# A change to a kernel

A Trainium2 kernel in Tile. Each change is traced through the code before it is run; then its result is given, and at the end why.

## The kernel

This version passes the check below. Parts that the changes do not touch are left out, as marked.

~~~python
from contextlib import ExitStack
import concourse.bass as bass
import concourse.tile as tile
from concourse import mybir
from concourse._compat import with_exitstack
F32 = mybir.dt.float32
I32 = mybir.dt.int32
AF = mybir.ActivationFunctionType
ALU = mybir.AluOpType
AX = mybir.AxisListType
PSUM = bass.MemoryType.PSUM
DRAM = bass.MemoryType.DRAM
C = 128
H = W = 56
RP = 59
XL = 62 * RP + 6
# ... lines 17 to 19 left out
E = 8
FF = 512
DD = 64
KF = 29
NPIX = H * W
P8 = 8
NB = H // P8
NP = NB * NB
NCB = NB + 1
PK = P8 * (P8 + 6)
# ... lines 30 to 35 stand in the diff
    at = INT0 + h0 * RP
    return ap[:, at : at + nh * RP].rearrange("p (h w) -> p h w", w=RP)[:, :, 0:W]
def rowbc(ap, n):
    return ap.rearrange("(o c) -> o c", o=1).broadcast_to([n, ap.shape[0]])
@with_exitstack
def conv_seq_kernel(ctx: ExitStack, tc: tile.TileContext, t: dict, out: bass.AP, dbg: dict):
    nc = tc.nc
    NI = t["xp"].shape[0]
    HI = NI // 2
    J = HI * NP
    cap = int(1.25 * (NI * NPIX) / E)
    NSLOT = E * cap
    assert NI % 4 == 0 and cap % 4 == 0
    const = ctx.enter_context(tc.tile_pool(name="const", bufs=1))
    route = ctx.enter_context(tc.tile_pool(name="route", bufs=1))
    route2 = ctx.enter_context(tc.tile_pool(name="route2", bufs=1))
    dram = ctx.enter_context(tc.tile_pool(name="dram", bufs=1, space=DRAM))
    banks = tc.tile_pool(name="psum", bufs=8, space=PSUM)
    psum = banks.__enter__()
    def bank(name):
        return psum.tile([128, 512], F32, tag="bank", name=name)
    def load(pool, name, shape, src, eng=None):
        s = pool.tile(shape, F32, name=name, tag=name)
        (eng or nc.sync).dma_start(out=s, in_=src)
        return s
    ident = load(const, "ident", [128, 128], t["ident"])
    ones = const.tile([128, 128], F32, name="ones")
    nc.vector.memset(ones, 1.0)
    eps6 = const.tile([128, 1], F32, name="eps6")
# ... lines 65 to 77 stand in the diff
    ) as a4, tc.tile_pool(
        name="a5", bufs=5
    ) as a5:
        dwbB = load(a1, "dwbB", [128, C], rowbc(t["dw_bias"], 128))
        gB = load(a1, "gB", [128, C], rowbc(t["ln_gamma"], 128))
        gC = load(a1, "gC", [C, 1], t["ln_gamma"].rearrange("(c o) -> c o", o=1))
# ... lines 84 to 89 left out
        def conv(g, c0, y):
# ... lines 91 to 95 left out
            for c4 in range(0, CB, CX):
# ... lines 97 to 102 left out
                ps = bank("psa")
# ... lines 104 to 120 left out
        def block(g, y, lg, t0, n):
# ... lines 122 to 124 left out
            made = {}
# ... lines 126 to 154 left out
            def across():
                made["yT"] = []
                for i0 in range(0, n, 4):
                    ni = min(4, n - i0)
                    pt = bank("pyt")
# ... lines 160 to 211 left out
        def choose(g, lg):
            cut = slice(g * TG, (g + 1) * TG)
# ... lines 214 to 216 left out
            for r in range(2):
                top = a2.tile([128, TG], F32, name=f"top{r}", tag=f"top{r}")
                first = firsts[r][:, cut]
# ... lines 220 to 253 left out
        def plan(g, y):
            end = g + 1 == HI // 2
            lg = a2.tile([128, TG, E], F32, name="lg")
            at = {}
# ... lines 258 to 264 left out
        behind = {}
        for g in range(HI // 2):
# ... lines 267 to 274 left out
            behind = plan(g, y)
        for k in sorted(behind):
            for phase in behind[k]:
                phase()
    banks.__exit__(None, None, None)
    psum_c = tc.tile_pool(name="psum_c", bufs=6, space=PSUM)
    psum = psum_c.__enter__()
    psum_r = tc.tile_pool(name="psum_r", bufs=2, space=PSUM)
# ... lines 283 to 303 stand in the diff
        W2f = c1.tile([C, E, FF], F32, name="W2")
        W2 = W2f.rearrange("p e (k c) -> p e k c", c=C)
        for e in range(E):
            nc.sync.dma_start(out=W2[:, e], in_=t["W2"][e].rearrange("(k p) c -> p k c", p=C))
        b1t = load(c1, "b1t", [C, E, FF // C], t["b1"].rearrange("(e k) p -> p e k", e=E))
        b2t = load(c1, "b2t", [128, E * C], rowbc(t["b2"].rearrange("e c -> (e c)"), 128))
# ... lines 310 to 317 left out
        def shift():
            pb = rbank("pb1")
            for e in range(E):
                for f in range(FF // C):
                    k = e * (FF // C) + f
                    nc.tensor.matmul(
                        pb[:, k : k + 1], lhsT=W1[:, e, f * C : (f + 1) * C], rhs=bC, start=True, stop=True
                    )
            bv = b1t.rearrange("p e f -> p (e f)")
            nc.vector.tensor_tensor(out=bv, in0=bv, in1=pb[:, : E * FF // C], op=ALU.add)
# ... lines 328 to 365 stand in the diff
                    accum_out=part[:, e - e0 : e - e0 + 1],
                )
            def settle(k):
                step = 2.0 ** -k
                nc.vector.tensor_scalar(
                    out=trial, in0=bank_["n"][:, :n], scalar1=float(cap), scalar2=step, op0=ALU.is_ge, op1=ALU.mult
                )
                nc.vector.tensor_tensor(out=thr[:, es], in0=thr[:, es], in1=trial, op=ALU.add)
            def begin(k):
                if k == 1:
                    nc.vector.memset(thr[:, es], 0.5)
                else:
                    settle(k - 1)
                nc.vector.tensor_scalar(
                    out=trial, in0=thr[:, es], scalar1=2.0 ** -k, scalar2=None, op0=ALU.add
                )
# ... lines 382 to 388 stand in the diff
                    steps.append(lambda i=i: count(ALU.is_ge, trial[:, i : i + 1], e0 + i))
                steps.append(total)
            def greater(i):
                if i == 0:
                    settle(24)
# ... lines 394 to 410 stand in the diff
            trial = b1.tile([128, 1], F32, name="trial0")
            less = b1.tile([128, 2], F32, name="less0")
            met = b1.tile([128, 3], F32, name="met0")
            num = b1.tile([128, 1], F32, name="num0")
            for k in range(22, -1, -2):
                q = float(1 << k)
                nc.vector.tensor_scalar(
                    out=less, in0=offs[:, k // 2, :], scalar1=lo, scalar2=None, op0=ALU.subtract
                )
                nc.vector.tensor_scalar(out=trial, in0=lo, scalar1=q, scalar2=None, op0=ALU.add)
                for i in range(2):
                    sign = b1.tile([128, J], I16, name="sign", tag="sign")
# ... lines 423 to 433 stand in the diff
                    out=met, in0=pn[:, :3], scalar=1.0, in1=caps, op0=ALU.mult, op1=ALU.is_ge, accum_out=num
                )
                nc.vector.scalar_tensor_tensor(
                    out=lo, in0=num, scalar=q, in1=lo, op0=ALU.mult, op1=ALU.add
                )
# ... lines 439 to 453 stand in the diff
        nc.gpsimd.memset(caps[:, 1:3], float(2 * cap - 128 * J))
        offs = b1.tile([128, 12, 2], F32, name="offs")
# ... lines 456 to 586 stand in the diff
                a, b = v[k % 2], v[1 - k % 2]
                d = 1 << k
                bit = bits[:, k] if late_gates else bit_
                nc.vector.tensor_single_scalar(bit, a, d, op=ALU.bitwise_and)
                nc.vector.tensor_scalar(out=bit, in0=bit, scalar1=0.0, scalar2=None, op0=ALU.is_gt)
                nc.vector.tensor_tensor(out=mv, in0=a, in1=bit, op=ALU.mult)
# ... lines 593 to 597 left out
                    carry(k)
            def carry(k):
                d = 1 << k
                bit = bits[:, k] if late_gates else bit_
# ... lines 602 to 614 stand in the diff
                    nc.vector.memset(val[:, WV:], 0.0)
                nc.vector.tensor_scalar(
                    out=hot, in0=blocks, scalar1=start[:, 3:4], scalar2=None, op0=ALU.is_equal
# ... lines 618 to 636 left out
            if late_gates:
                steps += into
                after = [gating] + [lambda k=k: carry(k) for k in range(nbit)] + with_
            else:
                steps += into + with_
                after = []
            def slots(r, s):
                if r == 0:
# ... lines 645 to 656 stand in the diff
            xT = c2.tile([C, 512], F32, name="xT")
# ... lines 658 to 669 stand in the diff
        def spans(ns):
            full = ns // 128
            return ([(128, slice(0, full))] if full else []) + (
                [(ns % 128, slice(full, full + 1))] if ns % 128 else []
            )
        def expert(e, c0, gates, ns, xT, tick, before):
            hT = c2.tile([C, FF // C, 512], F32, name="hT")
            for f in range(FF // C):
                ph = bank("ph")
# ... lines 679 to 711 left out
            def after():
# ... lines 713 to 717 left out
                for n, q in spans(ns):
                    at = row0 + q.start * 128
                    nc.sync.dma_start(
                        out=yf[at : at + (q.stop - q.start) * n, :].rearrange("(q p) c -> p q c", p=n),
                        in_=yo[:n, q],
# ... lines 723 to 778 stand in the diff
        for s in steps:
            s()
        chunks = list(range(0, NC, 4))
        now = fetch(ids, 0)
        begun = made["x"]
        with tc.issue_after(made[0, "i"].ins):
# ... lines 785 to 789 left out
        left = lambda: None
        pairs = {0: (1, 1), 1: (2, 2), 2: (4, 2), 3: (6, 2)}
        for e in range(E):
            todo = late
            if e + 1 < E:
                todo = todo + [lambda e=e: scale(e + 1)]
            if e in pairs:
                todo = todo + search(*pairs[e])
            if e == E - 1:
# ... lines 799 to 805 stand in the diff
                todo = todo + steps
            slots_ = len(chunks) * 4 - 6
            state = [0, 0]
            def tick():
                state[0] += 1
                with tc.issue_after(begun.ins):
                    while state[1] < len(todo) and state[1] * slots_ < state[0] * len(todo):
                        todo[state[1]]()
                        state[1] += 1
            for i, c0 in enumerate(chunks):
                if i + 1 < len(chunks):
# ... lines 817 to 837 stand in the diff
    psum1 = ctx.enter_context(tc.tile_pool(name="psum_g", bufs=1, space=PSUM))
    bC = load(d1, "beta", [C, 1], t["ln_beta"].rearrange("(c o) -> c o", o=1))
    eps5 = d1.tile([128, 1], F32, name="eps5")
    nc.vector.memset(eps5, 1.0e-5)
    def batchnorm(name):
        p = load(d1, name, [128, 5], t[name])
# ... lines 844 to 856 left out
    g2b = load(d1, "g2b", [128, 1], t["cg2_b"])
    gsc, gbi = batchnorm("cgbn")
    tau = load(d1, "tau", [128, 1], t["tau"])
    neg = load(d1, "neg", [128, 128], t["neg"])
    meanw = load(d1, "meanw", [128, 128], t["meanw"])
    rw = load(d1, "rw", [2 * W, 4 * KF], t["rw"])
# ... lines 863 to 915 stand in the diff
            nm = min(4, NB - m0)
            pt = bank("pxs")
            pv = pt[:, : nm * 128].rearrange("p (q m s) -> p q m s", m=nm, s=P8)
            for m in range(nm):
                nc.tensor.transpose(pv[:, :, m, :], xs[:, m0 + m, :], ident)
            for i in range(2):
                px = interior(xps[i], rb * P8, P8)[:, :, m0 * P8 : (m0 + nm) * P8]
# ... lines 923 to 930 stand in the diff
        def taps(pf, g, k0):
            for k in range(k0, k0 + 3):
                o = ((k // 3) * 3 + 8 * g) * RP + (k % 3) * 3
                for i in range(2):
                    step["pe"] = nc.tensor.matmul(
# ... lines 936 to 940 left out
                    )
            if k0 == 6:
                nc.scalar.activation(
# ... lines 944 to 951 stand in the diff
                place(pr * NB + g + 1, xps)
                yield NB * 64
            pf = psumf.tile([128, 512], F32, name="pf")
            for k0 in (0, 3, 6):
                taps(pf, g, k0)
# ... lines 957 to 961 left out
    def transform(src, n, m, by, to, copy, more=None):
        M = by.shape[1]
        def turn(i0):
            ni = min(4, n - i0)
            pt = bank("pt")
# ... lines 967 to 987 left out
        for bank_ in turned:
            yield product(*bank_)
    def back(pr, xps, feat):
# ... lines 991 to 1055 left out
        def attended(g):
            root = bank("root")
            nc.scalar.activation(root[:, : 8 * W], feat[:, 8 * g * W : 8 * (g + 1) * W], AF.Sqrt)
            for i in range(2):
                oa = ring.tile([128, 8 * W], F32, name="oa", tag="o")
                ov = oa[:DD].rearrange("p (h w) -> p h w", w=W)
                rv = root[i * DD : (i + 1) * DD, : 8 * W].rearrange("p (h w) -> p h w", w=W)
# ... lines 1063 to 1069 left out
        for q, k0 in enumerate(starts):
# ... lines 1071 to 1086 left out
        for q, k0 in enumerate(starts):
# ... lines 1088 to 1126 left out
        yield from transform(
            lambda j: T4[:, bass.DynSlice(j, 4 * KF, step=NT)], NT, 4 * KF, iw,
            lambda j, n: (j, n), absolute,
        )
    MAIN = 2 * (NT * (64 + 4 * KF) + KF * (64 + 4 * KF)) + NT * 128 + NB * 16 * W + 2 * -(-KF // 4) * 2 * KF
# ... lines 1132 to 1156 stand in the diff
            made += max(w, 0)
            goal = max(0, made - LEAD) * FRONT // (MAIN - LEAD)
            if w < 0:
                goal = max(goal, fed - w * 3 * 8 * W)
            worked(max(w, 0))
# ... lines 1162 to 1169 left out
        this = then
def constants(np):
# ... lines 1172 to 1177 left out
    R = np.concatenate([cos, sin], 1)
# ... lines 1179 to 1181 left out
    rw = np.kron(eye, R)
    both = np.array([[[1, 0], [0, -1]], [[1, 0], [0, 1]], [[0, 1], [1, 0]], [[0, -1], [1, 0]]])
    rh = np.einsum("hbl,xab->haxl", R.reshape(H, 2, KF), both)
    ih = np.einsum("blh,xab->xlah", inv.reshape(2, KF, H), both)
    inw = inv.reshape(2, KF, W).transpose(1, 0, 2).reshape(2 * KF, W)
# ... lines 1187 to 1212 stand in the diff
        "eye2": np.tile(np.eye(DD), (2, 1)).astype(f),
        "rw": rw.astype(f),
        "rh": rh.reshape(2 * H, 4 * KF).astype(f),
        "ih": ih.reshape(4 * KF, 2 * H).astype(f),
        "iw": iw.reshape(4 * KF, 2 * W).astype(f),
    }
def layouts(np, v):
# ... lines 1220 to 1224 left out
    xp = np.zeros((n, C, XL), f)
# ... lines 1226 to 1247 left out
    zero = np.zeros(DD, f)
    def bn(v, g, b, m, bias):
        return np.tile(np.stack([v, g, b, m, bias], 1), (128 // len(v), 1))
    return {
        "xp": xp,
# ... lines 1253 to 1260 stand in the diff
        "Wg": np.concatenate([L0["Wg"], np.zeros((C, 32 - E), f)], 1),
        "bg": L0["bg"],
        "W1": L0["W1"],
        "b1": L0["b1"].reshape(E * FF // C, C),
# ... lines 1265 to 1272 left out
        "cg2_b": np.tile(L1["cg2_b"], 2)[:, None],
        "tau": np.tile(np.repeat(L1["tau"].reshape(8), 8), 2)[:, None],
    }
def kernel(**inputs):
# ... lines 1277 to 1289 left out
    shape = tuple(_np.asarray(inputs["x"]).shape)
# ... lines 1291 to 1295 left out
~~~

## The check

Each version is built for the chip and then run in the instruction-level simulator with its race detector on. The run must end, and the outputs must be finite and agree with the reference within bounds. A version can fail by a data race, a semaphore race, a deadlock, NaN or inf, wrong values, a read of memory that it has not written, or a refusal by the build. The simulator fills memory that was never written with NaN and refuses most reads of bytes that still belong to an earlier tile. Tile gives a tile its slot at its first write; tiles of one tag take their slots in the order in which the code first writes them, while other ready work may be reordered; a deadlock over slots is found when the kernel is built.

## Change 1, to the kernel above

~~~diff
--- before.py
+++ after.py
@@ -30,6 +30,7 @@
 PKS = PK, 6 * (P8 + 6)
 CB = 8
 CX = 4
+FW = NB * 128
 EARLY = 5
 BIG = 1.0e30
 def interior(ap, h0, nh):
@@ -65,13 +66,12 @@
     nc.vector.memset(eps6, 1.0e-6)
     xf = dram.tile([J * 128, C], F32, name="xf")
     yf = dram.tile([NSLOT + 1, C], F32, name="yf")
-    xe = dram.tile([EARLY * NB * 128, C], F32, name="xe")
     xfv = xf.rearrange("(j p) c -> p j c", p=128)
-    xev = xe.rearrange("(j p) c -> p j c", p=128)
     rkey = tc.tile_pool(name="rkey", bufs=1)
     rk = rkey.__enter__()
-    firsts = [rk.tile([128, J], F32, name=f"first{r}") for r in (1, 2)]
-    w1, w2 = [rk.tile([128, J], F32, name=f"w{r}") for r in (1, 2)]
+    R = J // NB
+    firsts = [rk.tile([128, FW], F32, name=f"first{r}") for r in (1, 2)]
+    w1, w2 = [rk.tile([128, FW], F32, name=f"w{r}") for r in (1, 2)]
     TG = 2 * NP
     with tc.tile_pool(name="a1", bufs=1) as a1, tc.tile_pool(name="a2", bufs=2) as a2, tc.tile_pool(
         name="a4", bufs=4
@@ -283,21 +283,92 @@
     psumr = psum_r.__enter__()
     def rbank(name):
         return psumr.tile([128, 512], F32, tag="rbank", name=name)
+    NRB = NI // 2 * NB
+    rows = {}
+    left_ = {}
+    queued = []
+    summed = set()
+    step = {}
+    work = {"since": 0}
+    def release(upto=None):
+        if not queued:
+            return
+        r, make = queued.pop(0)
+        make(yf if upto is None else yf[:upto, :])
+        left_[r] -= 1
+    def gather(r):
+        if r >= NRB:
+            return
+        xs = d6.tile([128, NB, C], F32, name="xs")
+        nc.sync.dma_start(out=xs, in_=xfv[:, r * NB : (r + 1) * NB, :])
+        ys = []
+        for s in (slot1, slot2):
+            y = d6.tile([128, NB, C], F32, name="y")
+            for m in range(NB):
+                queued.append((r,
+                    lambda of, y=y, s=s, m=m: behind(nc.gpsimd.indirect_dma_start(
+                        out=y[:, m, :],
+                        out_offset=None,
+                        in_=of,
+                        in_offset=bass.IndirectOffsetOnAxis(ap=s[:, r * NB + m : r * NB + m + 1], axis=0),
+                    ))
+                ))
+            ys.append(y)
+        rows[r] = xs, ys
+        left_[r] = 2 * NB
+    def worked(w):
+        work["since"] += w
+        while work["since"] >= PACE:
+            work["since"] -= PACE
+            release()
+    def total(r):
+        if r >= NRB or r in summed:
+            return
+        while left_[r]:
+            release()
+        summed.add(r)
+        xs, ys = rows[r]
+        for y in ys:
+            nc.vector.tensor_tensor(out=xs, in0=xs, in1=y, op=ALU.add)
+    def inputs(pr):
+        xps = [d4.tile([C, XL], F32, name="xp") for i in range(2)]
+        for i in range(2):
+            nc.sync.dma_start(out=xps[i], in_=t["xp"][pr + i * HI])
+        return xps
+    full = {}
+    def ahead(i):
+        for r in [r for r, at in full.items() if i >= at + 2]:
+            del full[r]
+            with tc.issue_after(made["x"].ins):
+                total(r)
+        for k in range(2 + i % 2):
+            if not queued:
+                if len(rows) == EARLY:
+                    return
+                gather(len(rows))
+            r = queued[0][0]
+            upto = (E - 1) * cap + min(cap, (r + 1) * FW)
+            if i * 512 < upto - (E - 1) * cap + 2 * 512:
+                return
+            release(1 + upto)
+            if not left_[r]:
+                full[r] = i
     slot1 = route2.tile([128, J], I32, name="slot1")
     slot2 = route2.tile([128, J], I32, name="slot2")
-    slot3 = route2.tile([128, EARLY * NB], I32, name="slot3")
-    WV = 128 + J
+    WV = 128 + FW
     U = -(-WV // 128)
     nbit = (WV - 1).bit_length()
     NC = -(-cap // 128)
     I16 = mybir.dt.int16
-    with tc.tile_pool(name="b1", bufs=1) as b1, tc.tile_pool(name="b2", bufs=2) as b2, tc.tile_pool(
-        name="c1", bufs=1
-    ) as c1, tc.tile_pool(name="c2", bufs=2) as c2, tc.tile_pool(name="c4", bufs=4) as c4:
+    lists_ = ExitStack()
+    b1 = lists_.enter_context(tc.tile_pool(name="b1", bufs=1))
+    b2 = lists_.enter_context(tc.tile_pool(name="b2", bufs=2))
+    experts = ExitStack()
+    c1 = experts.enter_context(tc.tile_pool(name="c1", bufs=1, side="right"))
+    c2 = experts.enter_context(tc.tile_pool(name="c2", bufs=2, side="right"))
+    c4 = experts.enter_context(tc.tile_pool(name="c4", bufs=4, side="right"))
+    if True:
         below = load(b1, "below", [128, 128], t["below"])
-        order = load(b1, "order", [128, 5, 128], t["order"])
-        m_row, m_col, m_below, m_block, m_half = [order[:, i, :] for i in range(5)]
-        reset = load(b1, "reset", [128, J], rowbc(t["reset"], 128))
         lane = load(b1, "lane", [128, 1], t["lane"])
         iota = load(b1, "iota", [128, WV], rowbc(t["iota"], 128))
         W1 = load(c1, "W1", [C, E, FF], t["W1"].rearrange("e c f -> c e f"))
@@ -328,38 +399,38 @@
         zrow = c1.tile([1, C], F32, name="zrow")
         nc.vector.memset(zrow, 0.0)
         nc.sync.dma_start(out=yf[0:1, :], in_=zrow)
-        blocks = b1.tile([128, U, NC], F32, name="blocks")
+        blocks = b1.tile([R, U, NC], F32, name="blocks")
         for u in range(U):
             nc.vector.tensor_scalar(
-                out=blocks[:, u, :], in0=iota[:, :NC], scalar1=float(-u), scalar2=None, op0=ALU.add
-            )
-        token = b1.tile([128, WV], F32, name="token")
+                out=blocks[:, u, :], in0=iota[:R, :NC], scalar1=float(-u), scalar2=None, op0=ALU.add
+            )
+        token = b1.tile([R, WV], F32, name="token")
         nc.vector.tensor_scalar(
-            out=token, in0=iota, scalar1=-128.0, scalar2=128.0, op0=ALU.add, op1=ALU.mult
+            out=token, in0=iota[:R], scalar1=-128.0, scalar2=lane[:R], op0=ALU.add, op1=ALU.add
         )
-        nc.vector.tensor_scalar(out=token, in0=token, scalar1=lane, scalar2=None, op0=ALU.add)
-        key = b1.tile([128, E, J], F32, name="key")
-        def priorities(e):
-            other = b2.tile([128, J], F32, name="junk", tag="junk")
-            for out_, f in zip((key[:, e, :], other), firsts):
+        key = b1.tile([128, E, FW], F32, name="key")
+        def priorities(e, to=None, cut=slice(0, R), n=FW):
+            to = key[:R, e, :] if to is None else to
+            other = b2.tile([128, FW], F32, name="junk", tag="junk")[cut, :n]
+            for out_, f in zip((to, other), firsts):
                 nc.vector.scalar_tensor_tensor(
-                    out=out_, in0=f, scalar=float(E - e), in1=w1, op0=ALU.is_equal, op1=ALU.mult
-                )
-            nc.vector.tensor_tensor(out=key[:, e, :], in0=key[:, e, :], in1=other, op=ALU.add)
+                    out=out_, in0=f[cut, :n], scalar=float(E - e), in1=w1[cut, :n], op0=ALU.is_equal, op1=ALU.mult
+                )
+            nc.vector.tensor_tensor(out=to, in0=to, in1=other, op=ALU.add)
         thr = b1.tile([128, E], F32, name="thr")
         room = b1.tile([128, E], F32, name="room")
         def search(e0, n):
             es = slice(e0, e0 + n)
-            part = b2.tile([128, n], F32, name="part", tag="part")
+            part = b2.tile([R, n], F32, name="part", tag="part")
             trial = b2.tile([128, n], F32, name="trial", tag="trial")
             bank_ = {}
             steps = [lambda e=e: priorities(e) for e in range(e0, e0 + n)]
             def count(op, at, e):
-                junk = b2.tile([128, J], F32, name="junk", tag="junk")
-                nc.vector.tensor_scalar(
-                    out=junk,
-                    in0=key[:, e, :],
-                    scalar1=at,
+                junk = b2.tile([128, FW], F32, name="junk", tag="junk")
+                nc.vector.tensor_scalar(
+                    out=junk[:R],
+                    in0=key[:R, e, :],
+                    scalar1=at[:R],
                     scalar2=None,
                     op0=op,
                     op1=ALU.add,
@@ -382,7 +453,7 @@
                 count(ALU.is_ge, trial[:, 0:1], e0)
             def total():
                 pn = bank_["n"] = rbank("pn")
-                nc.tensor.matmul(pn[:, :n], lhsT=ones, rhs=part, start=True, stop=True)
+                nc.tensor.matmul(pn[:, :n], lhsT=ones[:R], rhs=part, start=True, stop=True)
             for k in range(1, 25):
                 steps.append(lambda k=k: begin(k))
                 for i in range(1, n):
@@ -394,17 +465,35 @@
                 count(ALU.is_gt, thr[:, e0 + i : e0 + i + 1], e0 + i)
             def rooms():
                 nc.vector.tensor_scalar(
-                    out=room[:, es], in0=bank_["n"][:, :n], scalar1=-1.0, scalar2=float(cap), op0=ALU.mult, op1=ALU.add
+                    out=room[:, es], in0=bank_["n"][:, :n], scalar1=-1.0, scalar2=float(cap + 1), op0=ALU.mult, op1=ALU.add
                 )
             for i in range(n):
                 steps.append(lambda i=i: greater(i))
             return steps + [total, rooms]
+        def turns():
+            todo = []
+            for a in (w1, *firsts, w2):
+                for m0 in range(0, NB, 4):
+                    nm = min(4, NB - m0)
+                    pt = bank("pkt")
+                    for m in range(nm):
+                        nc.tensor.transpose(
+                            pt[:R, m * 128 : (m + 1) * 128], a[:, bass.DynSlice(m0 + m, R, step=NB)], ident
+                        )
+                    todo.append(
+                        lambda a=a, pt=pt, m0=m0, nm=nm: nc.vector.tensor_copy(
+                            a[:R, m0 * 128 : (m0 + nm) * 128], pt[:R, : nm * 128]
+                        )
+                    )
+            return todo
         def search0():
-            priorities(0)
-            k0 = b2.tile([128, J], F32, name="k0", tag="tie")
+            first = key[:, E - 1, :J]
+            priorities(0, first, slice(0, 128), J)
+            k0 = key[:, E - 2, :J]
+            beside = turns()
             lo = b1.tile([128, 1], F32, name="lo")
             nc.vector.tensor_scalar(
-                out=k0, in0=key[:, 0, :], scalar1=-0.5, scalar2=2.0**24, op0=ALU.add, op1=ALU.mult
+                out=k0, in0=first, scalar1=-0.5, scalar2=2.0**24, op0=ALU.add, op1=ALU.mult
             )
             nc.vector.memset(lo, 0.0)
             part = b1.tile([128, 3], F32, name="part0")
@@ -423,11 +512,13 @@
                     nc.scalar.activation(
                         sign, k0, AF.Sign, bias=less[:, i : i + 1], accum_out=part[:, 1 + i : 2 + i]
                     )
-                junk = b2.tile([128, J], F32, name="junk", tag="junk")
-                nc.vector.tensor_scalar(
-                    out=junk, in0=k0, scalar1=trial, scalar2=None, op0=ALU.is_ge, op1=ALU.add,
+                junk = b2.tile([128, FW], F32, name="junk", tag="junk")
+                nc.vector.tensor_scalar(
+                    out=junk[:, :J], in0=k0, scalar1=trial, scalar2=None, op0=ALU.is_ge, op1=ALU.add,
                     accum_out=part[:, 0:1],
                 )
+                if beside:
+                    beside.pop(0)()
                 pn = rbank("pn")
                 nc.tensor.matmul(pn[:, :3], lhsT=ones, rhs=part, start=True, stop=True)
                 nc.vector.scalar_tensor_tensor(
@@ -439,15 +530,16 @@
             nc.vector.tensor_scalar(
                 out=thr[:, 0:1], in0=lo, scalar1=2.0**-24, scalar2=0.5, op0=ALU.mult, op1=ALU.add
             )
-            junk = b2.tile([128, J], F32, name="junk", tag="junk")
+            assert not beside
+            junk = b2.tile([128, FW], F32, name="junk", tag="junk")
             nc.vector.tensor_scalar(
-                out=junk, in0=key[:, 0, :], scalar1=thr[:, 0:1], scalar2=None, op0=ALU.is_gt, op1=ALU.add,
+                out=junk[:, :J], in0=first, scalar1=thr[:, 0:1], scalar2=None, op0=ALU.is_gt, op1=ALU.add,
                 accum_out=trial,
             )
             pn = rbank("pn")
             nc.tensor.matmul(pn[:, :1], lhsT=ones, rhs=trial, start=True, stop=True)
             nc.vector.tensor_scalar(
-                out=room[:, 0:1], in0=pn[:, :1], scalar1=-1.0, scalar2=float(cap), op0=ALU.mult, op1=ALU.add
+                out=room[:, 0:1], in0=pn[:, :1], scalar1=-1.0, scalar2=float(cap + 1), op0=ALU.mult, op1=ALU.add
             )
         caps = b1.tile([128, 3], F32, name="caps")
         nc.gpsimd.memset(caps[:, 0:1], float(cap))
@@ -456,131 +548,114 @@
         for k in range(12):
             for i in range(2):
                 nc.gpsimd.memset(offs[:, k, i : i + 1], 0.5 - (2 + i) * 4.0**k)
-        HJ = J // 2
-        NQB = J // NB
-        onesj = b1.tile([128, J], F32, name="onesj")
-        nc.vector.memset(onesj, 1.0)
-        s1f = b1.tile([128, J], F32, name="s1f")
-        s2f = b1.tile([128, J], F32, name="s2f")
+        HF = FW // 2
+        s1f = b1.tile([R, FW], F32, name="s1f")
+        s2f = b1.tile([R, FW], F32, name="s2f")
         nc.vector.memset(s1f, 0.0)
         nc.vector.memset(s2f, 0.0)
         made = {}
         def listing(e, ids, gates):
-            tie = b2.tile([128, J], F32, name="tie", tag="tie")
-            keep = b2.tile([128, J], F32, name="keep")
-            incl = b2.tile([128, J], F32, name="incl")
-            rank = b1.tile([128, J], F32, name="rank")
-            rows = b2.tile([128, NQB], F32, name="rows")
-            base = b2.tile([128, NQB], F32, name="base")
-            total = b2.tile([128, 1], F32, name="total")
+            tie = b2.tile([R, FW], I16, name="tie", tag="tie")
+            keep = b2.tile([R, FW], I16, name="keep")
+            incl = b2.tile([R, FW], F32, name="incl")
+            rank = b1.tile([R, FW], F32, name="rank")
+            lim = b2.tile([R, 2], F32, name="lim")
             bank_ = {}
             steps = []
+            def by_token(a):
+                return a.rearrange("p (m x s) -> p x m s", m=NB, s=P8)
+            tied = tie.rearrange("p (x m s) -> p x m s", m=NB, s=P8)
             def masks():
                 nc.vector.tensor_scalar(
-                    out=tie, in0=key[:, e, :], scalar1=thr[:, e : e + 1], scalar2=None, op0=ALU.is_equal
-                )
-                nc.vector.tensor_scalar(
-                    out=keep, in0=key[:, e, :], scalar1=thr[:, e : e + 1], scalar2=None, op0=ALU.is_gt
+                    out=tied, in0=by_token(key[:R, e, :]), scalar1=thr[:R, e : e + 1], scalar2=None, op0=ALU.is_equal
+                )
+                nc.vector.tensor_scalar(
+                    out=keep, in0=key[:R, e, :], scalar1=thr[:R, e : e + 1], scalar2=None, op0=ALU.is_gt
                 )
             steps.append(masks)
-            def along(h):
-                cut = slice(h * HJ, (h + 1) * HJ)
-                bank_["t"], bank_["u"] = rbank("prt"), rbank("pru")
-                nc.tensor.matmul(bank_["t"][:, :HJ], lhsT=m_row, rhs=tie[:, cut], start=True, stop=True)
-                nc.tensor.matmul(bank_["u"][:, :HJ], lhsT=m_col, rhs=tie[:, cut], start=True, stop=True)
-            def along2(h):
-                cut = slice(h * HJ, (h + 1) * HJ)
+            def count(to, of):
                 nc.vector.tensor_tensor_scan(
-                    out=incl[:, cut],
-                    data0=reset[:, cut],
-                    data1=bank_["t"][:, :HJ],
+                    out=to,
+                    data0=ones[:R, 0:1].broadcast_to([R, of.shape[1]]),
+                    data1=of,
                     initial=0.0,
                     op0=ALU.mult,
                     op1=ALU.add,
                 )
-                nc.vector.tensor_tensor(
-                    out=rank[:, cut], in0=bank_["u"][:, :HJ], in1=incl[:, cut], op=ALU.add
-                )
-            for h in range(2):
-                steps.append(lambda h=h: along(h))
-                steps.append(lambda h=h: along2(h))
-            def sums():
-                nc.vector.tensor_copy(rows, incl.rearrange("p (q c) -> p q c", c=NB)[:, :, NB - 1])
-                nc.vector.tensor_reduce(out=total, in_=rows, axis=AX.X, op=ALU.add)
+            def ranks(h):
+                cut = slice(h * HF, (h + 1) * HF)
+                count(rank[:, cut], tie[:, cut])
             def rowsums():
                 pb = bank_["b"] = rbank("prb")
-                nc.tensor.matmul(pb[:, :NQB], lhsT=m_block, rhs=rows, start=True, stop=True)
-                nc.tensor.matmul(pb[:, 128 : 128 + NQB], lhsT=m_below, rhs=rows, start=True, stop=True)
-                nc.tensor.matmul(pb[:, 256:257], lhsT=m_half, rhs=total, start=True, stop=True)
-            def ranks():
+                ends = rank.rearrange("p (h f) -> p h f", h=2)[:, :, HF - 1]
+                nc.tensor.matmul(pb[:R, 0:2], lhsT=below[:R, :R], rhs=ends, start=True, stop=True)
+                nc.tensor.matmul(pb[:R, 2:3], lhsT=ones[:R, :R], rhs=rank[:, HF - 1 : HF], start=True, stop=True)
+            def limits():
                 pb = bank_["b"]
-                nc.vector.tensor_copy(total, pb[:, 256:257])
-                nc.vector.tensor_tensor_scan(
-                    out=base, data0=onesj[:, :NQB], data1=pb[:, :NQB], initial=total, op0=ALU.mult, op1=ALU.add
-                )
-                nc.vector.tensor_tensor(out=base, in0=pb[:, 128 : 128 + NQB], in1=base, op=ALU.add)
-                rv = rank.rearrange("p (q c) -> p q c", c=NB)
-                nc.vector.tensor_tensor(
-                    out=rv, in0=rv, in1=base.unsqueeze(2).broadcast_to([128, NQB, NB]), op=ALU.add
-                )
+                nc.vector.tensor_scalar(
+                    out=lim, in0=pb[:R, 0:2], scalar1=-1.0, scalar2=room[:R, e : e + 1], op0=ALU.mult, op1=ALU.add
+                )
+                nc.vector.tensor_tensor(out=lim[:, 1:2], in0=lim[:, 1:2], in1=pb[:R, 2:3], op=ALU.subtract)
             def kept():
-                nc.vector.scalar_tensor_tensor(
-                    out=tie, in0=rank, scalar=room[:, e : e + 1], in1=tie, op0=ALU.is_lt, op1=ALU.mult
-                )
-                nc.vector.tensor_tensor(out=keep, in0=keep, in1=tie, op=ALU.add)
+                for h in range(2):
+                    cut = slice(h * HF, (h + 1) * HF)
+                    nc.vector.scalar_tensor_tensor(
+                        out=tie[:, cut], in0=rank[:, cut], scalar=lim[:, h : h + 1], in1=tie[:, cut],
+                        op0=ALU.is_lt, op1=ALU.mult,
+                    )
+                nc.vector.tensor_tensor(out=by_token(keep), in0=by_token(keep), in1=tied, op=ALU.add)
+            steps += [lambda: ranks(0), lambda: ranks(1), rowsums, limits, kept]
             def before():
-                nc.vector.tensor_tensor_scan(
-                    out=incl, data0=onesj, data1=keep, initial=0.0, op0=ALU.mult, op1=ALU.add
-                )
-            start = b2.tile([128, 4], F32, name="start")
-            start_i = b2.tile([128, 1], I32, name="start_i")
+                count(incl, keep)
+            start = b2.tile([R, 4], F32, name="start")
+            start_i = b2.tile([R, 1], I32, name="start_i")
             def starts():
                 pb = bank_["s"] = rbank("pst")
-                nc.tensor.matmul(pb[:, :1], lhsT=below, rhs=incl[:, J - 1 : J], start=True, stop=True)
+                nc.tensor.matmul(pb[:R, :1], lhsT=below[:R, :R], rhs=incl[:, FW - 1 : FW], start=True, stop=True)
             def starts2():
                 pb = bank_["s"]
                 nc.vector.tensor_scalar(
-                    out=start[:, 0:1], in0=pb[:, :1], scalar1=float(e * cap + 1), scalar2=None, op0=ALU.add
-                )
-                nc.vector.tensor_copy(start_i, pb[:, :1])
+                    out=start[:, 0:1], in0=pb[:R, :1], scalar1=float(e * cap + 1), scalar2=None, op0=ALU.add
+                )
+                nc.vector.tensor_copy(start_i, pb[:R, :1])
                 nc.vector.tensor_single_scalar(start_i, start_i, 127, op=ALU.bitwise_and)
                 nc.vector.tensor_copy(start[:, 1:2], start_i)
                 nc.vector.tensor_scalar(
                     out=start[:, 2:3], in0=start[:, 1:2], scalar1=-1.0, scalar2=128.0, op0=ALU.mult, op1=ALU.add
                 )
-                nc.vector.tensor_tensor(out=start[:, 3:4], in0=pb[:, :1], in1=start[:, 1:2], op=ALU.subtract)
+                nc.vector.tensor_tensor(out=start[:, 3:4], in0=pb[:R, :1], in1=start[:, 1:2], op=ALU.subtract)
                 nc.vector.tensor_scalar(
                     out=start[:, 3:4], in0=start[:, 3:4], scalar1=1.0 / 128, scalar2=None, op0=ALU.mult
                 )
-            v = [b2.tile([128, WV], I16, name=f"v{i}") for i in range(2)]
-            mv = b2.tile([128, WV], I16, name="mv")
+            v = [b2.tile([R, WV], I16, name=f"v{i}") for i in range(2)]
+            mv = b2.tile([R, WV], I16, name="mv")
             late_gates = e == 0
             if late_gates:
-                if nbit * WV <= 2 * (E - 2) * J:
-                    bits = key[:, 2:, :].rearrange("p e j -> p (e j)").bitcast(I16)[:, : nbit * WV]
+                if nbit * WV <= 2 * (E - 2) * FW:
+                    bits = key[:R, 2:, :].rearrange("p e j -> p (e j)").bitcast(I16)[:, : nbit * WV]
                     bits = bits.rearrange("p (k w) -> p k w", w=WV)
                 else:
-                    bits = b1.tile([128, nbit, WV], I16, name="bits")
+                    bits = b1.tile([R, nbit, WV], I16, name="bits")
             else:
-                bit_ = b2.tile([128, WV], I16, name="bit")
-            gv = b1.tile([128, U * 128], F32, name="gv")
+                bit_ = b2.tile([R, WV], I16, name="bit")
+            gv = b1.tile([R, U * 128], F32, name="gv")
             def shifts():
                 nc.vector.memset(v[0][:, :128], 0.0)
                 nc.vector.tensor_tensor(out=incl, in0=incl, in1=keep, op=ALU.subtract)
-                nc.vector.tensor_tensor(out=rank, in0=iota[:, :J], in1=incl, op=ALU.subtract)
+                nc.vector.tensor_tensor(out=rank, in0=iota[:R, :FW], in1=incl, op=ALU.subtract)
                 nc.vector.scalar_tensor_tensor(
                     out=v[0][:, 128:], in0=rank, scalar=start[:, 2:3], in1=keep, op0=ALU.add, op1=ALU.mult
                 )
             def gating():
                 nc.vector.memset(gv[:, :128], 0.0)
-                nc.vector.tensor_copy(gv[:, 128:WV], w2)
+                nc.vector.tensor_copy(gv[:, 128:WV], w2[:R])
                 if WV < U * 128:
                     nc.vector.memset(gv[:, WV:], 0.0)
                 nc.vector.tensor_scalar(
-                    out=tie, in0=firsts[0], scalar1=float(E - e), scalar2=None, op0=ALU.is_equal
-                )
-                nc.vector.copy_predicated(gv[:, 128:WV], tie.bitcast(I32), w1)
-            steps += [sums, rowsums, ranks, kept, before, starts, starts2, shifts]
+                    out=tie, in0=firsts[0][:R], scalar1=float(E - e), scalar2=None, op0=ALU.is_equal
+                )
+                nc.vector.copy_predicated(gv[:, 128:WV], tie, w1[:R])
+            steps += [before, starts, starts2, shifts]
             if not late_gates:
                 steps.append(gating)
             def move(k):
@@ -602,13 +677,13 @@
                 nc.vector.copy_predicated(gv[:, : WV - d], bit[:, d:], gv[:, d:WV])
             for k in range(nbit):
                 steps.append(lambda k=k: move(k))
-            val = b1.tile([128, U * 128], F32, name="val")
-            hot = b2.tile([128, U, NC], F32, name="hot")
+            val = b1.tile([R, U * 128], F32, name="val")
+            hot = b2.tile([R, U, NC], F32, name="hot")
             def values():
                 a = v[nbit % 2]
                 vl = val[:, :WV]
                 nc.vector.scalar_tensor_tensor(
-                    out=vl, in0=a, scalar=128.0, in1=token, op0=ALU.mult, op1=ALU.add
+                    out=vl, in0=a, scalar=1.0, in1=token, op0=ALU.mult, op1=ALU.add
                 )
                 nc.vector.scalar_tensor_tensor(out=vl, in0=a, scalar=0.0, in1=vl, op0=ALU.is_gt, op1=ALU.mult)
                 if WV < U * 128:
@@ -645,12 +720,25 @@
                     nc.vector.scalar_tensor_tensor(
                         out=incl, in0=incl, scalar=start[:, 0:1], in1=keep, op0=ALU.add, op1=ALU.mult
                     )
+                mine = b2.tile([128, FW], F32, name="junk", tag="junk")[:R]
                 nc.vector.scalar_tensor_tensor(
-                    out=tie, in0=firsts[r], scalar=float(E - e), in1=incl, op0=ALU.is_equal, op1=ALU.mult
-                )
-                nc.vector.tensor_tensor(out=s, in0=s, in1=tie, op=ALU.add)
+                    out=mine, in0=firsts[r][:R], scalar=float(E - e), in1=incl, op0=ALU.is_equal, op1=ALU.mult
+                )
+                nc.vector.tensor_tensor(out=s, in0=s, in1=mine, op=ALU.add)
             late = after + [lambda: slots(0, s1f), lambda: slots(1, s2f)]
             return steps, late
+        chain = {"on": False}
+        def behind(g):
+            if chain["on"]:
+                if "last" in chain:
+                    tc.add_manual_dep(
+                        g.ins,
+                        chain["last"].name,
+                        mybir.DependencyInfo(mybir.DependencyClass.NoSync, mybir.DependencyReason.DATA),
+                        reason="order of gathers",
+                    )
+                chain["last"] = g.ins
+            return g
         def fetch(ids, c0):
             ns = min(512, cap - c0 * 128)
             xg = c4.tile([128, 4, C], F32, name="xg")
@@ -658,12 +746,12 @@
             pt = bank("pxt")
             for q in range(-(-ns // 128)):
                 n = min(128, ns - q * 128)
-                nc.gpsimd.indirect_dma_start(
+                behind(nc.gpsimd.indirect_dma_start(
                     out=xg[:n, q, :],
                     out_offset=None,
                     in_=xf,
                     in_offset=bass.IndirectOffsetOnAxis(ap=ids[:n, c0 + q : c0 + q + 1], axis=0),
-                )
+                ))
                 nc.tensor.transpose(pt[:, q * 128 : q * 128 + n], xg[:n, q, :], ident[:n, :n])
             made["x"] = nc.vector.tensor_copy(xT[:, :ns], pt[:, :ns])
             return ns, xT
@@ -723,56 +811,20 @@
                     )
             return after
         def lists():
-            return b2.tile([128, NC], I32, name="ids"), b2.tile([128, NC], F32, name="gates")
-        def early():
-            last = 1 + (E - 1) * cap
-            EJ = EARLY * NB
-            idx = [b1.tile([128, EJ], I32, name=f"idx{r}") for r in range(2)]
-            spare = [
-                [w[:, 2 * i : 2 * i + 2].rearrange(f"p e {d} -> p (e {d})")[:, : NB * C] for i in range(3)]
-                for w, d in ((W1, "f"), (W2f, "f"))
-            ]
-            def indices():
-                part = b1.tile([128, EJ], F32, name="part_e")
-                rest = b1.tile([128, EJ], F32, name="rest")
-                nc.vector.tensor_tensor(out=rest, in0=s1f[:, :EJ], in1=s2f[:, :EJ], op=ALU.add)
-                for s, i in zip((s1f, s2f), idx):
-                    nc.vector.scalar_tensor_tensor(
-                        out=part, in0=s[:, :EJ], scalar=float(last), in1=s[:, :EJ], op0=ALU.is_lt, op1=ALU.mult
-                    )
-                    nc.vector.tensor_copy(i, part)
-                    nc.vector.tensor_tensor(out=rest, in0=rest, in1=part, op=ALU.subtract)
-                nc.vector.tensor_copy(slot3, rest)
-            def begin(rb):
-                nc.sync.dma_start(
-                    out=spare[rb % 2][0].rearrange("p (m c) -> p m c", c=C), in_=xfv[:, rb * NB : (rb + 1) * NB, :]
-                )
-            def rows_(rb, r, ms):
-                for m in ms:
-                    nc.gpsimd.indirect_dma_start(
-                        out=spare[rb % 2][1 + r][:, m * C : (m + 1) * C],
-                        out_offset=None,
-                        in_=yf[:last, :],
-                        in_offset=bass.IndirectOffsetOnAxis(
-                            ap=idx[r][:, rb * NB + m : rb * NB + m + 1], axis=0
-                        ),
-                    )
-            def sums(rb):
-                xs, *ys = spare[rb % 2]
-                for y in ys:
-                    nc.vector.tensor_tensor(out=xs, in0=xs, in1=y, op=ALU.add)
-                nc.sync.dma_start(
-                    out=xev[:, rb * NB : (rb + 1) * NB, :], in_=xs.rearrange("p (m c) -> p m c", c=C)
-                )
-            steps = [indices]
-            for rb in range(EARLY):
-                steps.append(lambda rb=rb: begin(rb))
-                for r in range(2):
-                    for ms in (range(4), range(4, NB)):
-                        steps.append(lambda rb=rb, r=r, ms=ms: rows_(rb, r, ms))
-                    if r == 0 and rb > 0:
-                        steps.append(lambda rb=rb: sums(rb - 1))
-            return steps + [lambda: None, lambda: None, lambda: sums(EARLY - 1)]
+            return c2.tile([128, NC], I32, name="ids"), c2.tile([128, NC], F32, name="gates")
+        def locate():
+            for s, slot in ((s1f, slot1), (s2f, slot2)):
+                to = slot.rearrange("p (r m) -> p m r", m=NB)
+                for m0 in range(0, NB, 4):
+                    nm = min(4, NB - m0)
+                    pt = rbank("pst")
+                    for m in range(nm):
+                        nc.tensor.transpose(
+                            pt[:, m * R : (m + 1) * R], s[:, (m0 + m) * 128 : (m0 + m + 1) * 128], ident[:R, :R]
+                        )
+                    nc.vector.tensor_copy(
+                        to[:, m0 : m0 + nm, :], pt[:, : nm * R].rearrange("p (m r) -> p m r", r=R)
+                    )
         ids, gates = lists()
         search0()
         steps, late = listing(0, ids, gates)
@@ -799,7 +851,14 @@
                 for s in late + [left]:
                     s()
                 left = lambda: None
-                todo = early()
+                locate()
+                lists_.close()
+                rkey.__exit__(None, None, None)
+                d4 = ctx.enter_context(tc.tile_pool(name="d4", bufs=4))
+                d6 = ctx.enter_context(tc.tile_pool(name="d6", bufs=6))
+                first_inputs = inputs(0)
+                chain["on"] = True
+                todo = []
             if e + 1 < E:
                 ids2, gates2 = lists()
                 steps, late = listing(e + 1, ids2, gates2)
@@ -817,21 +876,19 @@
                     then = fetch(ids, chunks[i + 1])
                 elif e + 1 < E:
                     then = fetch(ids2, 0)
+                if e == E - 1:
+                    ahead(i)
                 left = expert(e, c0, gates, *now, tick, left)
                 now = then
             assert state[1] == len(todo)
             if e + 1 < E:
                 ids, gates = ids2, gates2
         left()
-        nc.vector.tensor_copy(slot1, s1f)
-        nc.vector.tensor_copy(slot2, s2f)
     psum_r.__exit__(None, None, None)
     psum_c.__exit__(None, None, None)
-    rkey.__exit__(None, None, None)
+    experts.close()
     d1 = ctx.enter_context(tc.tile_pool(name="d1", bufs=1))
     d2 = ctx.enter_context(tc.tile_pool(name="d2", bufs=2))
-    d4 = ctx.enter_context(tc.tile_pool(name="d4", bufs=4))
-    d6 = ctx.enter_context(tc.tile_pool(name="d6", bufs=6))
     ring = ctx.enter_context(tc.tile_pool(name="ring", bufs=6))
     psum = ctx.enter_context(tc.tile_pool(name="psum_d", bufs=5, space=PSUM))
     psumf = ctx.enter_context(tc.tile_pool(name="psum_f", bufs=2, space=PSUM))
@@ -863,53 +920,6 @@
     rh = load(d1, "rh", [2 * H, 4 * KF], t["rh"])
     ih = load(d1, "ih", [4 * KF, 2 * H], t["ih"])
     iw = load(d1, "iw", [4 * KF, 2 * W], t["iw"])
-    NRB = NI // 2 * NB
-    AHEAD = 4
-    rows = {}
-    left = {}
-    queued = []
-    step = {}
-    work = {"since": 0}
-    def release():
-        if not queued:
-            return
-        r, make = queued.pop(0)
-        g = make()
-        left[r] -= 1
-    def gather(r):
-        if r >= NRB:
-            return
-        xs = d4.tile([128, NB, C], F32, name="xs")
-        nc.sync.dma_start(out=xs, in_=(xev if r < EARLY else xfv)[:, r * NB : (r + 1) * NB, :])
-        ys, todo = [], []
-        for s in (slot3,) if r < EARLY else (slot1, slot2):
-            y = d6.tile([128, NB, C], F32, name="y")
-            for m in range(NB):
-                todo.append((r,
-                    lambda y=y, s=s, m=m: nc.gpsimd.indirect_dma_start(
-                        out=y[:, m, :],
-                        out_offset=None,
-                        in_=yf,
-                        in_offset=bass.IndirectOffsetOnAxis(ap=s[:, r * NB + m : r * NB + m + 1], axis=0),
-                    )
-                ))
-            ys.append(y)
-        rows[r] = xs, ys
-        left[r] = len(todo)
-        queued.extend(todo)
-    def worked(w):
-        work["since"] += w
-        while work["since"] >= PACE:
-            work["since"] -= PACE
-            release()
-    def total(r):
-        if r >= NRB:
-            return
-        while left[r]:
-            release()
-        xs, ys = rows[r]
-        for y in ys:
-            nc.vector.tensor_tensor(out=xs, in0=xs, in1=y, op=ALU.add)
     def place(r, xps):
         xs, rb = rows.pop(r)[0], r % NB
         for m0 in range(0, NB, 4):
@@ -923,8 +933,6 @@
                 pi = pv[:, i * P8 : (i + 1) * P8].rearrange("p r m s -> p r (m s)")
                 nc.vector.scalar_tensor_tensor(out=px, in0=pi, scalar=bC, in1=px, op0=ALU.add, op1=ALU.add)
     def front(pr, xps, feat):
-        for i in range(2):
-            nc.sync.dma_start(out=xps[i], in_=t["xp"][pr + i * HI])
         def follow(r):
             total(r + 2)
             gather(r + 5)
@@ -944,8 +952,6 @@
                     feat[:, 8 * g * W : 8 * (g + 1) * W], pf[:, : 8 * W], AF.Gelu, scale=bsc, bias=bsh
                 )
         place(pr * NB, xps)
-        if pr == 0:
-            gather(AHEAD)
         yield NB * 64
         for g in range(NB):
             if g + 1 < NB:
@@ -1132,25 +1138,18 @@
     FRONT = NB * (NB * 64 + 9 * 8 * W)
     LEAD = MAIN // 6
     PACE = (MAIN - NT * 128 + FRONT) / (2 * NP + NB)
-    for r in range(AHEAD):
-        gather(r)
-    while queued:
-        release()
     for r in range(2):
         total(r)
-    def pair():
-        return (
-            [d4.tile([C, XL], F32, name="xp") for i in range(2)],
-            d2.tile([128, NPIX], F32, name="feat"),
-        )
-    this = pair()
+    def pair(pr):
+        return inputs(pr) if pr else first_inputs, d2.tile([128, NPIX], F32, name="feat")
+    this = pair(0)
     for w in front(0, *this):
         for i in range(4):
             release()
     for pr in range(NI // 2):
         then, steps = None, iter(())
         if pr + 1 < NI // 2:
-            then = pair()
+            then = pair(pr + 1)
             steps = front(pr + 1, *then)
         made = fed = 0
         for w in back(pr, *this):
@@ -1187,26 +1186,10 @@
     iw = np.einsum("kw,ab->kabw", inw / 2, eye)
     blk = np.kron(np.eye(16), np.ones((8, 8)))
     p = np.arange(128)
-    ph, pr, ps = p // 64, p // P8 % P8, p % P8
-    half, row = ph[:, None] == ph[None, :], pr[:, None] == pr[None, :]
-    one = half & (ps[:, None] == 0)
-    m_row = (half & row).astype(f)
-    m_block = one.astype(f)
-    order = np.stack(
-        [
-            m_row,
-            (half & row & (ps[:, None] < ps[None, :])).astype(f) - m_row,
-            (one & (pr[:, None] < pr[None, :])).astype(f) - m_block,
-            m_block,
-            ((ph[:, None] < ph[None, :]) & (ps[:, None] == 0)).astype(f),
-        ],
-        1,
-    )
     return {
         "ident": np.eye(128, dtype=f),
         "below": (p[:, None] < p[None, :]).astype(f),
-        "order": order,
-        "lane": p.astype(f)[:, None],
+        "lane": (FW * p).astype(f)[:, None],
         "revi": (E - np.arange(E)).astype(f),
         "neg": ((blk - 1) * BIG).astype(f),
         "meanw": (blk / 8).astype(f),
@@ -1253,8 +1236,7 @@
         "x8": x8.reshape(n // 4, C // CB, PK, CB, 4 * NCB * NB),
         "wt0": wt[:, :, :, :, 0].reshape(C // CB, PK, CB, P8 * P8),
         "wt1": wt[:, :6, :, :, 1].reshape(C // CB, 6 * (P8 + 6), CB, P8 * P8),
-        "iota": np.arange(128 + n // 2 * NP, dtype=f),
-        "reset": np.tile((np.arange(NB) > 0).astype(f), n // 2 * NB),
+        "iota": np.arange(128 + FW, dtype=f),
         "dw_bias": L0["dw_bias"],
         "ln_gamma": L0["ln_gamma"],
         "ln_beta": L0["ln_beta"],
~~~

### Trace

1. The diff, hunk by hunk.
 - Constants: FW = NB*128 = 7*128 = 896.
 - `firsts`, `w1`, `w2` become [128, FW]; R = J // NB; the DRAM tile `xe` goes.
 - The gather helpers move up; `gather` takes `xs` and `y` from d6; `ahead`, `inputs`, `release(upto)` are new.
 - Pools: b1, b2 in `lists_`; c1, c2, c4 on the right side in `experts`. `order` and `reset` go.
 - `blocks`, `token`, `key`, `priorities` move to [R, ...] rows of FW columns.
 - `search`: `part` is [R, n], counts read `key[:R, e, :]`; `room` uses cap + 1.
 - `turns` is new: PSUM tiles "pkt" and copies into w1, firsts, w2.
 - `search0`: uses `key[:, E-1, :J]` and `key[:, E-2, :J]`, with `beside` copies.
 - `listing`: masks, scans, limits, starts, gating and values on R rows, `tie`/`keep` in I16.
 - `behind`, `locate`, and the early closing of `lists_` and `rkey`.
 - The last stage loses its gather helpers; constants lose `order` and `reset`.

2. Shapes. J = HI*49 and R = HI*7, so R*128 = HI*896 = J*128/7 * 1: the grid [R, 896] holds as many tokens as [128, J]. The listing hunk needs R ≤ 128 and J ≤ 896, both meaning HI ≤ 18. NI is not printed; for HI = 8, R = 56 and J = 392; for HI = 16, R = 112 and J = 784. Correction of the first count: 128*J = 128*49*HI = 6272*HI, and R*896 = 7*896*HI = 6272*HI, so they agree.

3. `turns`. For each of four arrays, m0 = 0 gives nm = 4 and m0 = 4 gives nm = 3, so eight "pkt" tiles. The transposes read `a[:, bass.DynSlice(m0 + m, R, step=NB)]`, last column 6 + 7*(R-1) = J - 1, which phase one fills. Output [R, 128] goes to at most 512 columns, one bank. The loop `range(22, -1, -2)` has 12 trips and pops one copy each, so eight are popped and `assert not beside` holds.
 Could slots deadlock? `bank` has 6 slots in psum_c. The seventh transpose group needs the first copy; that copy needs no matmul of the search. The eighth needs the second copy, which follows the first `pn` round on VectorE. That `pn` matmul has another tag and pool and is ready, so it may be placed ahead of the blocked transposes. No cycle.

4. Do the in-place copies destroy inputs? Copy 0 writes `w1[:R, 0:512]` after both w1 transposes have been traced as readers, and `priorities(0, first, slice(0, 128), J)` read w1 and firsts earlier. Tile's tracked write-after-read dependencies hold the copy behind them. Closed.

5. `search0` buffers. `first = key[:, E - 1, :J]` is written by `priorities` with `to=first`; `k0 = key[:, E - 2, :J]` is written by the tensor_scalar. All 128 partitions and columns 0 to J-1 are written before being read by the Sign activation and the is_ge count. Their later reuse as key rows 7 and 6 comes in `search(6, 2)`, which rewrites them through `key[:R, e, :]`. The `bits` alias over key rows 2 to 7 is used by listing 0, and rows 2 and 3 are rewritten only at e = 1, after the late steps. Closed.

6. Who writes each row of `key`, in grid layout, before `listing` reads it? `masks` reads `key[:R, e, :]` in two instructions. For e = 1 to 7, `pairs = {0: (1, 1), 1: (2, 2), 2: (4, 2), 3: (6, 2)}` calls `search`, whose first steps are `priorities(e)`, with default `to = key[:R, e, :]`.
 For e = 0 the old `search0` began `priorities(0)`, which filled `key[:, 0, :]`. The new one calls `priorities(0, first, slice(0, 128), J)`, and `first` is row E-1 = 7. Is row 0 filled anywhere else? The body of `search0` is wholly printed: after the loop come `thr`, `assert not beside`, a count over `first`, `pn` and `room`. No second `priorities(0)` stands there. `beside` copies only to w1, firsts and w2. The main sequence is `search0()`, `steps, late = listing(0, ids, gates)`, then `for s in steps: s()`, with nothing between. `steps.append(masks)` is the first step of listing 0, so no step in an unprinted part of `listing` that is appended afterwards precedes it.

7. Following it. At the first step of listing 0, VectorE runs `out=tied, in0=by_token(key[:R, e, :])` with e = 0, over partitions 0 to R-1 and bytes 0 to 3583 of key's row. The tile `key` did get its slot, through the write to row 7, but row 0 has no write. The slot lies in b1, opened after the a1, a2, a4 and a5 pools closed, so its bytes may be those of an earlier stage's tile, or bytes never written. Either way the read is of memory this kernel has not written as `key`. No dependency orders it, since there is no writer, and no schedule can supply one. If a NaN were merely compared, is_equal and is_gt would select nothing, and expert 0's list would be empty, giving wrong values later; the unwritten read itself comes first.

8. Remaining places. `copy_predicated(gv[:, 128:WV], tie, w1[:R])` uses an I16 mask, the dtype `carry` already takes with `bit`. `lim` with cap + 1 matches the inclusive scan of ties: rank < room + 1 replaces the zero-based rank < room. `rowsums` reads `rank` at column HF-1 = 447 of both halves, then `limits` subtracts the first-half totals for the second half. `token` = iota - 128 + 896*p, and val = shift + token, the grid position.

9. Lifetimes. `lists_.close()` closes b2 then b1, then rkey is closed, after `locate` and the late steps; d4 and d6 then reuse the space, and Tile's releases order the new tiles behind the old readers. `ids` and `gates` moved to c2, which stays open. `ahead` limits the gathers to `yf[:1 + upto]`, with `upto` at least two chunks behind; the ordering there rests on tracked DRAM writes. The SBUF total cannot be formed from the printed lines.

10. Weighing. The grid form of expert 0's priorities is read with no earlier write, and this holds on every schedule. The gather window and the space total remain only possible faults. The forecast is that the simulator stops at, or reports, the read of `key[:R, 0, :]`; a NaN report or plain wrong values are the lesser alternatives.

Verdict before the run: it reads memory that it has not written, or goes out of bounds (chance of passing: 5 in 100).

### Result

The version read memory that it had not written, or went out of bounds.

~~~text
RuntimeError: Attempt to read data for sbuf tensor key_10109 (id: 916) accessed memory that's potentially conflicting with
  - stay0_110 (line 89, id: 20)
~~~

## Trying a fix

Steps 6 and 7 found this fault. The read tile `key_10109` is `key`, whose row 0 `masks` reads for expert 0 with no write before it; the bytes still belong to `stay0_110`, the earlier tile of line 89. The repair must fill row 0 after the `beside` copies.

~~~diff
--- before.py
+++ after.py
@@ -532,4 +532,5 @@
             )
             assert not beside
+            priorities(0)
             junk = b2.tile([128, FW], F32, name="junk", tag="junk")
             nc.vector.tensor_scalar(
~~~

After the eighth copy, `w1` and `firsts` hold the grid on R partitions and 896 columns, so `priorities(0)` fills exactly what `masks` reads, with the same products that gave the threshold. It takes one more rotating `junk` tile and no new space. `first` and `k0` lie in rows 7 and 6, untouched. What remains is a second fault behind the first: the early gathers, the right-side pools or the space total. Chance of passing: 84 in 100.

The patched version passed the check.

The run confirms that row 0 was the missing write and that no second fault lay behind it in the simulator or the build; the patched version was not run on a chip. The patch cures the fault and gives up no part of the change. It places `priorities(0)` after the search loop; an entry appended to `beside` would be another place, since the twelve trips leave four after the eight copies.

## Why change 1 failed

The deciding rule, that the simulator refuses most reads of bytes that have not been written under the tile's own name, comes from the stated check and the message. Before the change, `search0` began with `priorities(0)`, whose output was `key[:, 0, :]` itself, and that protected the read in `listing(0, ids, gates)`. By the code a chip would be harmed too (not run): expert 0's masks would come from stale bytes.

The trace in hindsight. The forecast was right, and by the real cause: step 6 decided it by asking who writes each row of `key` in grid layout and finding no writer for row 0. Step 7 left open whether the bytes were never written or held an earlier tile; the message names an earlier tile, `stay0_110`. Step 1's summary is loose: `blocks` is [R, U, NC], `token` is [R, WV], and `key` keeps 128 partitions, of which only the first R are used in the grid layout.

The patched version keeps the popped copies, the gather window and the pool closings. Its pass therefore answers, for the simulator and the build, the doubts on slots in step 3, and on the gathers and the space total in steps 9 and 10. It says nothing of the chip. Step 9's space total rested on lines left out, as that step said.

To carry over. When a change sends a helper's output to a scratch slice of the same tile, list for each row that is later read who still writes it before the first read.
